# A change to a kernel

A Trainium2 kernel in raw Bass. Each change is traced through the code before it is run; then its result is given, and at the end why.

## The inputs

From the reference program:

~~~python
kernel_name = 'mk_decoder_postln_d2_seqx_r2_0e640f'
~~~

The reference program's inputs, by name, type and shape:

~~~text
x: float32 [8, 100, 512]
ctx_1024: float32 [8, 722, 512]
L0_attn_Wq: float32 [512, 512]
L0_attn_bq: float32 [512]
L0_attn_Wk: float32 [512, 512]
L0_attn_bk: float32 [512]
L0_attn_Wv: float32 [512, 512]
L0_attn_bv: float32 [512]
L0_attn_Wo: float32 [512, 512]
L0_attn_bo: float32 [512]
L0_xattn_WQ: float32 [512, 512]
L0_xattn_WK: float32 [512, 512]
L0_xattn_WV: float32 [512, 512]
L0_ffn_gate_w: float32 [512, 8]
L0_ffn_gate_b: float32 [8]
L0_ffn_w1: float32 [8, 512, 512]
L0_ffn_b1: float32 [8, 512]
L0_ffn_w2: float32 [8, 512, 512]
L0_ffn_b2: float32 [8, 512]
L0_ffn_w3: float32 [8, 512, 512]
L0_ffn_b3: float32 [8, 512]
L1_attn_Wq: float32 [512, 512]
L1_attn_Wk: float32 [512, 512]
L1_attn_Wv: float32 [512, 512]
L1_attn_Wo: float32 [512, 512]
L1_attn_W_down_kv: float32 [512, 128]
L1_attn_W_up_k: float32 [128, 512]
L1_attn_W_up_v: float32 [128, 512]
L1_xattn_Wq: float32 [1024, 512]
L1_xattn_bq: float32 [1024]
L1_xattn_Wk: float32 [1024, 512]
L1_xattn_bk: float32 [1024]
L1_xattn_Wv: float32 [1024, 512]
L1_xattn_bv: float32 [1024]
L1_xattn_Wo: float32 [512, 1024]
L1_xattn_bo: float32 [512]
L1_ffn_kernel: bfloat16 [512, 512]
L1_ffn_input_scale: float32 [1]
L1_ffn_kernel_scale: float32 [1]
L1_ffn_bias: bfloat16 [512]
~~~

## The kernel

This version passes the check below. Parts that the changes do not touch are left out, as marked.

~~~python
from contextlib import ExitStack
import numpy as np
import concourse.bass as bass
from concourse import mybir
ALU = mybir.AluOpType
ACT = mybir.ActivationFunctionType
AX = mybir.AxisListType
F32 = mybir.dt.float32
FR = mybir.dt.float32r
BF16 = mybir.dt.bfloat16
I32 = mybir.dt.int32
U32 = mybir.dt.uint32
P = 128
B, T, D = 8, 100, 512
S = 722
NH, HD = 16, 32
C = D // P
HPC = P // HD
N = B * T
HALF = N // 2
KT = -(-S // P)
LAST = S - (KT - 1) * P
HID = 1024
HC = HID // P
E = 8
# ... lines 26 to 32 stand in the diff
SPARE = E * REGION
ROWS = {"L0_attn_bq": 0, "L0_attn_bk": 1, "L0_attn_bv": 2, "L1_xattn_bq": 3, "L1_xattn_bk": 5,
        "L1_xattn_bv": 7, "L0_ffn_b1": 9, "L0_ffn_b2": 17, "L0_ffn_b3": 25}
NROWS = 33
def constants():
    f = np.float32
    theta = (f(5000.0) ** (f(-2.0) * np.arange(HD // 2, dtype=f) / f(HD))).astype(f)
    theta = np.tile(np.concatenate([theta, theta]), HPC)
    angle = (np.arange(1, T + 1, dtype=f)[None, :] * theta[:, None]).astype(f)
    rot = np.zeros((P, P), f)
    for h in range(HPC):
# ... lines 44 to 49 stand in the diff
    shrink = f(HD) ** f(-0.5)
    e = np.arange(E)
    tile = np.arange(MT)
    flat = lambda a: np.tile(np.asarray(a, f).reshape(1, -1), (P, 1))
    route = np.concatenate([
        flat(e * REGION), flat(np.tile(np.arange(REGION // P) * P, (E, 1))), flat(e[None, :] < e[:, None]),
        flat(np.tile(tile[:, None], (1, E))), flat(e), flat(P * tile)], axis=1)
# ... lines 57 to 63 stand in the diff
class Pair:
    def __init__(self, hi, lo):
        self.hi, self.lo = hi, lo
    def __getitem__(self, key):
        return Pair(self.hi[key], self.lo[key])
def times(a, b):
    return three(a.hi, a.lo, b.hi, b.lo)
# ... lines 71 to 74 left out
def program(nc, g, out):
    ctx = ExitStack()
    with ctx:
        def sb(name, shape, dt=F32, where=ctx):
            return where.enter_context(nc.sbuf_tensor(name, shape, dt))
        def pair(name, shape, where=ctx):
            return Pair(sb(name + "_hi", shape, FR, where), sb(name + "_lo", shape, FR, where))
        held = []
        def sem(name):
            held.append(nc.alloc_semaphore(name=name))
            return held[-1]
# ... lines 86 to 89 left out
        ps = ctx.enter_context(nc.psum_tensor("ps", [P, 8, 512], F32))
        ident = sb("ident", [P, P])
# ... lines 92 to 95 left out
        xT = pair("xT", [P, C, N])
# ... lines 97 to 101 left out
        def product_stage(name, jobs, banks=8, first=0):
            filled, hi_done, lo_done = sem(name + "_filled"), sem(name + "_hi"), sem(name + "_lo")
            with nc.Block() as block:
                @block.tensor
                def _(pe):
                    for n, (emit, view, *_r) in enumerate(jobs):
                        if n >= banks:
                            pe.wait_ge(lo_done, n - banks + 1)
                        emit(nc.tensor, view(ps[:, first + n % banks, :])).then_inc(filled, 1)
                @block.scalar
                def _(act):
                    for n, (emit, view, dst, bias, scale) in enumerate(jobs):
                        act.wait_ge(filled, n + 1)
                        src = view(ps[:, first + n % banks, :])
                        to = dst.hi if isinstance(dst, Pair) else dst
                        nc.scalar.activation(to, src, ACT.Identity, bias=0.0 if bias is None else bias,
                                             scale=scale).then_inc(hi_done, 1)
                @block.vector
                def _(dve):
                    for n, (emit, view, dst, bias, scale) in enumerate(jobs):
                        dve.wait_ge(hi_done, n + 1)
                        if not isinstance(dst, Pair):
                            if n:
                                dve.wait_ge(lo_done, n)
                            dve.sem_inc(lo_done, 1)
                            continue
                        src = view(ps[:, first + n % banks, :])
                        if scale != 1.0:
                            assert bias is None
                            nc.vector.scalar_tensor_tensor(dst.lo, src, scale, dst.hi.bitcast(F32),
                                                           ALU.mult, ALU.subtract).then_inc(lo_done, 1)
                        elif bias is not None:
                            nc.vector.scalar_tensor_tensor(dst.lo, src, bias, dst.hi.bitcast(F32),
                                                           ALU.add, ALU.subtract).then_inc(lo_done, 1)
                        else:
                            nc.vector.tensor_tensor(dst.lo, src, dst.hi.bitcast(F32),
                                                    ALU.subtract).then_inc(lo_done, 1)
        def tile_job(products, dst, rows=P, cols=HALF, bias=None, scale=1.0):
            return (lambda pe, bank: emit_products(pe, bank, products),
                    lambda bank: bank[0:rows, 0:cols], dst, bias, scale)
        def flip_job(blocks, dst, rows=P, cols=512, bias=None):
# ... lines 143 to 148 left out
        def turn_weight(w, dst, nrow=C, ncol=C):
            res = []
            for c in range(ncol):
                for r0 in range(0, nrow, 4):
                    rn = min(4, nrow - r0)
                    res.append(flip_job([(k * P, w[:, r0 + k, c * P:(c + 1) * P]) for k in range(rn)],
                                        dst[:, c, r0 * P:(r0 + rn) * P], cols=rn * P))
            return res
        def project(wT, src, dst, bias=None, scale=1.0, kc=C, mc=C):
            res = []
            for m in range(mc):
                for h in range(2):
                    products = []
# ... lines 162 to 164 left out
                    res.append(tile_job(products, dst[:, m, h * HALF:(h + 1) * HALF],
                                        bias=None if bias is None else bias(m), scale=scale))
            return res
        def split_stage(name, items):
            hi_done, lo_done = sem(name + "_hi"), sem(name + "_lo")
            with nc.Block() as block:
                @block.scalar
                def _(act):
                    for to, src in items:
                        nc.scalar.activation(to.hi, src, ACT.Identity).then_inc(hi_done, 1)
                @block.vector
                def _(dve):
                    for n, (to, src) in enumerate(items):
                        dve.wait_ge(hi_done, n + 1)
                        nc.vector.tensor_tensor(to.lo, src, to.hi.bitcast(F32),
                                                ALU.subtract).then_inc(lo_done, 1)
        def fold_stage(name, chunks, a_rows, b_rows, dst, b_pair=None, extras=(), extra_jobs=()):
# ... lines 182 to 190 left out
            with nc.Block() as block:
# ... lines 192 to 236 left out
                def _(pe):
                    for k in range(chunks):
# ... lines 239 to 241 left out
                        for m in range(C):
                            products = times(pa[:, s, m * P:(m + 1) * P], b_)
# ... lines 244 to 246 left out
                        for n, (column, rows_, lhs, rhs) in enumerate(extras):
                            mm = nc.tensor.matmul(ps[0:rows_, C, column:column + 1], lhs(k, ra[:, s, :], rb[:, s, :]),
                                                  rhs(k), start=(k == 0 and n == 0), stop=(k == chunks - 1),
                                                  skip_group_check=True)
# ... lines 251 to 266 left out
        def norm_stage(name, emit, residual, gain=None, turned=True, z=None, plain=None):
# ... lines 268 to 270 left out
            with nc.Block() as block:
                @block.tensor
                def _(pe):
                    def flips(b):
                        pe.wait_ge(normed, b + 1)
                        if b >= 2:
                            pe.wait_ge(lo_done if plain is None else hi_done, b - 1)
# ... lines 278 to 291 left out
                def _(dve):
                    def first(b):
# ... lines 294 to 297 left out
                        else:
                            col, rows = gain(b)
                            nc.vector.scalar_tensor_tensor(z[0:T, b % 2, :], rows, col, ps[0:T, b % 4, :],
                                                           ALU.mult, ALU.add).then_inc(aggr, 1)
# ... lines 302 to 308 left out
                    def second(b):
                        dve.wait_ge(rooted, 2 * b + 2)
                        nc.vector.tensor_scalar(x[0:T, b, :], x[0:T, b, :], mv[0:T, b, 0:1], rstd[0:T, b:b + 1],
                                                ALU.subtract, ALU.mult).then_inc(normed, 1)
# ... lines 313 to 336 left out
                def _(act):
                    if turned:
                        for b in range(B):
                            act.wait_ge(turned_s, b + 1)
                            nc.scalar.activation((xT.hi if plain is None else plain)[:, :, b * T:(b + 1) * T],
                                                 ps[:, 4 + b % 2, 0:C * T].rearrange("p (c t) -> p c t", c=C),
                                                 ACT.Identity).then_inc(hi_done, 1)
        minus_half = sb("minus_half", [P, 1])
        hid = lambda a: a.rearrange("(c p) d -> p c d", p=P)
        natural = lambda w, r=C: w.rearrange("(r p) i -> p r i", p=P)
        gw = sb("gate_w", [P, C, E])
        gb = sb("gate_b", [E, 1])
        iota8 = sb("iota8", [P, E])
        ph = ExitStack()
        cos, sin, rot = sb("cos", [P, T], F32, ph), sb("sin", [P, T], F32, ph), sb("rot", [P, P], F32, ph)
# ... lines 352 to 360 stand in the diff
        rst = ExitStack()
        raw = [sb(f"l0_raw{i}", [P, C, D], F32, rst) for i in range(3)]
        raw.append(kf[:, :, 0:D])
        causal_f = kf[0:T, 0, D:D + T]
        rows = bo_rows[0:NROWS, :]
        loads = []
        for key, at in ROWS.items():
            table = g[key]
            n = table.shape[0] if len(table.shape) == 2 else table.shape[0] // D
            if len(table.shape) == 1:
                table = table.rearrange("(r i) -> r i", i=D)
            loads.append((rows[at:at + n, :], table))
        started, cleared = sem("started"), nc.alloc_semaphore(name="rows_cleared")
        rows_dram = nc.dram_tensor("expert_rows", [SPARE + P, XW], F32).ap()
# ... lines 375 to 389 stand in the diff
            def _(sp):
                sp.wait_ge(started, 1)
                sp.dma_start(rows_dram.rearrange("(p r) c -> p r c", p=P),
                             nothing[:].unsqueeze(1).to_broadcast([P, (SPARE + P) // P, XW])).then_inc(cleared, 16)
        jobs = [flip_job([(c * NROWS, rows[:, c * P:(c + 1) * P]) for c in range(C)],
                         BT[:, :, :].rearrange("p c r -> p (c r)"), cols=C * NROWS)]
        for b in range(B):
# ... lines 397 to 400 left out
            jobs.append((emit, lambda bank: bank[:, 0:C * T].rearrange("p (c t) -> p c t", c=C),
                         xT[:, :, b * T:(b + 1) * T], None, 1.0))
        product_stage("turn_x", jobs)
        def add_bias(rows_landed, done):
            nc.gpsimd.wait_ge(rows_landed, 16)
            for b in range(B):
                nc.gpsimd.tensor_tensor(x[0:T, b, :], x[0:T, b, :], bo_rows[0:T, :], ALU.add).then_inc(done, 1)
        def attention_stage(name, q, k, v, yT, masked, decay, phase, rows_landed=None):
# ... lines 409 to 486 stand in the diff
                        return ps[0:T, r, 0:C * T].rearrange("q (c k) -> q c k", c=C)
                    def clipped(b, r):
                        dve.wait_ge(sc[r], b + 1)
                        if b >= 2:
                            dve.wait_ge(tp, at["w", b - 2, r] + 1)
                        nc.vector.tensor_scalar(E_[:, b % 2, r, :, :], raw_scores(b, r), -CLAMP, CLAMP,
                                                ALU.max, ALU.min).then_inc(clip, 1)
                    def soft(b, r):
                        e, m = E_[:, b % 2, r, :, :], mx[:, b % 2, r, :]
                        if decay is not None:
                            s = e
                            dve.wait_ge(faded, unit(b, r))
                        else:
                            s = raw_scores(b, r)
# ... lines 501 to 570 stand in the diff
                        add_bias(rows_landed, residual)
                    if decay is not None:
                        for b in range(B):
                            for r in range(HPC):
                                pool.wait_ge(clip, unit(b, r))
                                e = E_[:, b % 2, r, :, :]
                                nc.gpsimd.tensor_tensor(e, e, decay[:, :].unsqueeze(1).to_broadcast([T, C, T]),
                                                        ALU.mult).then_inc(faded, 1)
        await_stage(in_w)
        product_stage("turn_w0", turn_weight(raw[0], wq) + turn_weight(raw[1], wk) + turn_weight(raw[2], wv))
        bo0_landed, = issue_stage("in_bo0", [[(bo_rows[:], g["L0_attn_bo"].partition_broadcast(P))]])
        masked = sem("mask")
        with nc.Block() as block:
            @block.vector
# ... lines 585 to 603 stand in the diff
                "made", "biased", "swapped", "t1", "t2", "added"))
            t1, t2 = sb("rope_t1", [P, 2, HALF], F32, wst), sb("rope_t2", [P, 2, HALF], F32, wst)
            f = sb("rope_f", [P, 4, HALF], F32, wst)
            jobs = [(w, m, h, q) for w, q in ((wq, True), (wk, False)) for m in range(C) for h in range(2)]
            NQ = len(jobs) // 2
            table = lambda t: t[:, :].unsqueeze(1).to_broadcast([P, HALF // T, T])
            by_batch = lambda a: a.rearrange("p (b t) -> p b t", t=T)
            with nc.Block() as block:
                @block.tensor
                def _(pe):
# ... lines 614 to 619 left out
                    for n, (w, m, h, q) in enumerate(jobs):
                        if n >= 4:
                            pe.wait_ge(biased, n - 3)
                        products = []
                        for k in range(C):
                            products += times(w[:, k, m * P:(m + 1) * P], xT[:, k, h * HALF:(h + 1) * HALF])
                        emit_products(nc.tensor, ps[:, n % 4, 0:HALF], products).then_inc(made, 1)
# ... lines 627 to 630 left out
                def _(act):
                    for n, (w, m, h, q) in enumerate(jobs):
# ... lines 633 to 635 left out
                        nc.scalar.activation(f[:, n % 4, :], ps[:, n % 4, 0:HALF], ACT.Identity,
                                             bias=brow("L0_attn_bq" if q else "L0_attn_bk")(m)).then_inc(biased, 1)
                @block.gpsimd
                def _(pool):
                    for n in range(len(jobs)):
# ... lines 641 to 643 left out
                        nc.gpsimd.tensor_tensor(by_batch(t1[:, n % 2, :]), by_batch(f[:, n % 4, :]),
                                                table(cos_q if jobs[n][3] else cos), ALU.mult).then_inc(t1s, 1)
                @block.vector
                def _(dve):
                    for n, (w, m, h, q) in enumerate(jobs):
# ... lines 649 to 651 left out
                        nc.vector.tensor_tensor(by_batch(t2[:, n % 2, :]), by_batch(ps[:, 4 + n % 4, 0:HALF]),
                                                table(sin_q if q else sin), ALU.mult).then_inc(t2s, 1)
                        dve.wait_ge(t2s, n + 1)
                        dve.wait_ge(t1s, n + 1)
                        to = (qf if q else kf)[:, m, h * HALF:(h + 1) * HALF]
                        nc.vector.tensor_tensor(to, t1[:, n % 2, :], t2[:, n % 2, :], ALU.add).then_inc(added, 1)
# ... lines 658 to 664 stand in the diff
            (yT[:, k, b * T:(b + 1) * T], wo[:, k, :]) for k in range(C)]), x)
        ph.close()
        free_semaphores()
        def float8_steps(dst, v_, m_):
            return [
                lambda: nc.vector.tensor_scalar(m_.bitcast(I32), v_.bitcast(I32), 0x7F800000, None, ALU.bitwise_and),
                lambda: nc.vector.tensor_scalar(m_, m_, 2.0 ** -6, 1.5 * 2.0 ** 20, ALU.max, ALU.mult),
# ... lines 672 to 676 left out
        def context_stage(name, qT, aT_out, queries_share, phase, scale, rowsum=None, qbk=None,
                          rows_landed=None, beside=None):
            raw = [xf[:, :, :].rearrange("p c n -> p (c n)")[:, 0:KT * D].rearrange("p (j d) -> p j d", d=D),
# ... lines 680 to 687 left out
            landed = [sem(f"{name}_landed{i}") for i in range(2)]
            (split_hi, split_lo, split_lo_pool, used, filled, scored, peak, less, ex, sm, even, a_done, a_hi, a_lo,
             w_hi, w_lo, ready_s, summed) = (sem(f"{name}_{s}") for s in (
                 "split_hi", "split_lo", "split_lo_pool", "used", "filled", "scored", "peak", "less", "exp",
                 "sum", "even", "a_done", "a_hi", "a_lo", "w_hi", "w_lo", "copied", "rowsum"))
            zeroed, residual = sem(name + "_zeroed"), sem(name + "_residual")
            RING = 4 if queries_share else 5
            SB, AB = 5, 7
            read = [sem(f"{name}_read{i}") for i in range(RING)]
# ... lines 697 to 702 left out
            order = [("c", 0, j, part) for j in range(KT) for part in range(2)]
# ... lines 704 to 709 left out
            at = {key: n for n, key in enumerate(order)}
            bank = lambda key: at[key] % RING
            def is_read(eng, key):
                eng.wait_ge(read[bank(key)], at[key] // RING + 1)
            def lo_ready(eng, b, j):
                if j in POOL_TILES:
                    eng.wait_ge(split_lo_pool, len(POOL_TILES) * b + POOL_TILES.index(j) + 1)
                else:
                    mine = [i for i in range(KT) if i not in POOL_TILES]
                    eng.wait_ge(split_lo, len(mine) * b + mine.index(j) + 1)
            by_part = lambda t, part: t.lo if part else t.hi
            with nc.Block() as block:
# ... lines 722 to 733 left out
                def _(pe):
                    def claim(key):
                        if at[key] >= RING:
                            pe.wait_ge(read[bank(key)], at[key] // RING)
                        return ps[:, bank(key), :]
                    def turn_tile(b, j):
                        for part in range(2):
                            pe.wait_ge(split_hi, KT * b + j + 1) if part == 0 else lo_ready(pe, b, j)
                            to = claim(("c", b, j, part))
# ... lines 743 to 748 left out
                    def scores(b):
                        for j in range(KT):
                            for part in range(2):
                                is_read(pe, ("c", b, j, part))
                        if b >= 1:
                            pe.wait_ge(ready_s if queries_share else ex, b)
                        for k0, w in ((0, 512), (512, S - 512)):
                            mm = emit_products(nc.tensor, ps[0:T, SB + k0 // 512, 0:w], [
                                p for k in range(C) for p in times(qT[:, k, b * T:(b + 1) * T], ct[:, k, k0:k0 + w])])
                        mm.then_inc(scored, 1)
                    def turn_p(b):
                        pe.wait_ge(ready_s if queries_share else ex, b + 1)
                        for i, rows_, j0, j1 in PARTS:
                            to = claim(("p", b, i, 0))
# ... lines 763 to 766 left out
                    def value(b, j):
# ... lines 768 to 775 left out
                        products = times(pT[0:keys(j), j, :], cn[0:keys(j), b % 2, j, :])
# ... lines 777 to 785 left out
                    def turn_a(b):
                        for part in range(2):
                            pe.wait_ge(a_lo if part else a_hi, b + 1)
                            to = claim(("a", b, 0, part))
# ... lines 790 to 818 left out
                def _(act):
# ... lines 820 to 826 left out
                    def turned(b, js):
# ... lines 828 to 845 left out
                    def weights(b):
# ... lines 847 to 855 left out
                        for part in PARTS:
                            src = turned_p(act, b, *part)
                            _, rows_, j0, j1 = part
                            nc.scalar.activation(pT.hi[0:rows_, j0:j1, :], src, ACT.Identity).then_inc(w_hi, 1)
                    def expo(b):
                        for i in range(2):
                            is_read(act, ("p", b, i, 0))
                        nc.scalar.activation(pk[:], pk[:], ACT.Exp, scale=scale).then_inc(ex, 1)
# ... lines 864 to 871 left out
                    def out_turned(b):
                        key = ("a", b, 0, 0)
# ... lines 874 to 913 left out
                def _(dve):
# ... lines 915 to 922 left out
                    def turned(b, js):
                        for j in js:
                            key = ("c", b, j, 1)
# ... lines 926 to 929 left out
                    def peaks(b):
# ... lines 931 to 941 left out
                        for part in PARTS:
                            src = turned_p(dve, b, *part)
                            i, rows_, j0, j1 = part
# ... lines 945 to 1021 left out
        ph = ExitStack()
        wv = pair("x0_wv", [P, C, D], ph)
# ... lines 1024 to 1034 left out
        yT = xT
# ... lines 1036 to 1045 left out
        decay = sb("decay", [T, T], F32, late)
# ... lines 1047 to 1049 left out
        ph = ExitStack()
# ... lines 1051 to 1053 left out
        NL = 3
        w = sb("ffn_w", [P, 2, NL, C, D], F32, ff)
        bias = sb("ffn_bias", [P, 2, NL, D], F32, ff)
# ... lines 1057 to 1069 left out
        OWN = 8
        PER = C * N // XW
# ... lines 1072 to 1105 left out
        for key, n in (("base", E), ("steps", E * (REGION // P)), ("before", E * E), ("tile", MT * E),
                       ("expert", E), ("row", MT)):
# ... lines 1108 to 1111 left out
        with nc.Block() as block:
            CH = {}
            @block.vector
            def _(dve):
# ... lines 1116 to 1136 left out
                for b in range(B):
                    ins = nc.vector.max(m8[:, b, :], prn[:, b, :])
                step(ins)
                for b in range(B):
                    ins = nc.vector.max_index(i8[:, b, :], m8[:, b, :], prn[:, b, :])
# ... lines 1142 to 1167 left out
                tiles_of, begin, full, rank = (count[:, n, :] for n in range(1, 5))
# ... lines 1169 to 1172 left out
                step(nc.vector.tensor_tensor(square, by(tables["before"], E), across(tiles_of), ALU.mult))
                step(nc.vector.tensor_reduce(begin, square, AX.X, ALU.add))
                step(nc.vector.tensor_tensor(square, by(tables["before"], E), across(full), ALU.mult))
# ... lines 1176 to 1263 left out
        RING = 3
# ... lines 1265 to 1271 left out
        turned, kept, gated, rect, used, v_hi, v_lo = (sem("ffn_" + s) for s in (
# ... lines 1273 to 1275 left out
        with nc.Block() as block:
# ... lines 1277 to 1293 left out
            def _(pe):
                parity, need = {}, {}
                def turn(n):
                    i, l = units[n]
                    if l == 0:
                        pe.wait_ge(gathered[i], 16)
                        src = rows_of_tile(i)
                    else:
                        pe.wait_ge(added[l - 1], i + 1)
                        src = h_rows[:, l - 1, :]
                    if n >= 2:
                        pe.wait_ge(kept, n - 1)
                    for c in range(C):
                        mm = nc.tensor.transpose(ps[:, 3 + n % 2, c * P:(c + 1) * P], src[:, c * P:(c + 1) * P], ident[:, :])
                    mm.then_inc(turned, 1)
                def layer(n):
# ... lines 1310 to 1314 left out
                    pe.wait_ge(kept, n + 1)
# ... lines 1316 to 1337 left out
            def _(act):
                def keep(n):
                    i, l = units[n]
                    act.wait_ge(turned, n + 1)
                    if n >= RING:
                        before, lb = units[n - RING]
                        act.wait_ge(made[lb], before + 1)
                    nc.scalar.activation(hT[:, n % RING, :, :], ps[:, 3 + n % 2, :].rearrange("p (c t) -> p c t", c=C),
                                         ACT.Relu if l else ACT.Identity).then_inc(kept, 1)
# ... lines 1347 to 1355 left out
                nc.scalar.activation(Vn.hi[:, :], ps[0:E, 5, :], ACT.Identity).then_inc(v_hi, 1)
            @block.vector
            def _(dve):
                parity = {}
                for n, (i, l) in enumerate(units):
# ... lines 1361 to 1365 left out
                    dst = y[:, i % 2, :] if l == NL - 1 else h_rows[:, l, :]
# ... lines 1367 to 1373 left out
            def _(pool):
                for i in range(MT):
                    pool.wait_ge(gathered[i], 16)
                    nc.gpsimd.tensor_tensor(gates[:, i, :], rows_of_tile(i)[:, D:XW], mine[:, i, :],
                                            ALU.mult).then_inc(gated, 1)
        ff.close()
        norm_stage("norm2", lambda pe, bank, b: emit_products(pe, bank, [
            (indT[:, b * T:(b + 1) * T], Vn.hi[:, :]), (indT[:, b * T:(b + 1) * T], Vn.lo[:, :])]), x)
        ph.close()
        free_semaphores()
        land1 = sb("l1_land1", [P, 2 * C * D], F32, landing)
# ... lines 1385 to 1391 stand in the diff
            (rq, natural(g["L1_attn_Wq"]))]])
        qf, kf = sb("l1_q", [P, C, N], F32, ph), sb("l1_k", [P, C, N], F32, ph)
        v = sb("l1_v", [T, B, NH, VW], F32, ph)
        st1 = ExitStack()
        kv_sum = sem("kv_sum")
        with nc.Block() as block:
            @block.vector
# ... lines 1399 to 1405 stand in the diff
        chunked = lambda t: Pair(*(h[:, 0, :].rearrange("l (c d) -> l c d", c=C) for h in (t.hi, t.lo)))
        sT = pair("l1_sT", [P, C, D], st1)
        latT = pair("l1_latT", [P, 1, N], st1)
        product_stage("turn_kv", turn_weight(rk, sT))
        await_stage(in_l1b)
        split_stage("split_l1", [(pd[:, :, :], rd), (chunked(pu), ru), (chunked(pw), rw), (pq[:, :, :], rq)])
        product_stage("down", [tile_job([p for k in range(C) for p in times(sT[:, k, m * P:(m + 1) * P], pd[:, k, :])],
# ... lines 1413 to 1416 left out
        product_stage("lat", project(wd, xT, latT, mc=1) + project(pq, xT, qf, scale=scale1))
        product_stage("up", fjobs(project(pu, latT, xT, kc=1), kf) + value_jobs(latT, pw, v, kc=1))
        st1.close()
        yT = xf
        ra = land0[:].rearrange("p (c d) -> p c d", c=HC)
        rb = land1[:].rearrange("p (c d) -> p c d", c=C)
# ... lines 1423 to 1429 stand in the diff
        col = lambda key, k: BT[:, k % C, ROWS[key] + k // C:ROWS[key] + k // C + 1]
        await_stage(in_ro)
        norm_stage("norm3", lambda pe, bank, b: emit_products(pe, bank, [
            (yT[:, k, b * T:(b + 1) * T], ro[:, k, :]) for k in range(C)]), x)
        free_semaphores()
        ph.close()
# ... lines 1436 to 1448 left out
        ph = ExitStack()
# ... lines 1450 to 1465 left out
        ones = sem("ones1")
        with nc.Block() as block:
            @block.vector
            def _(dve):
                nc.vector.memset(ones_col[:].bitcast(F32), 1.0).then_inc(ones, 1)
                dve.wait_ge(*in_f8)
                nc.vector.reciprocal(sc_in[:, 1:2], sc_in[:, 0:1]).then_inc(ones, 1)
                nc.vector.reciprocal(sc_k[:, 1:2], sc_k[:, 0:1]).then_inc(ones, 1)
                nc.vector.tensor_tensor(sc_in[:, 2:3], sc_in[:, 0:1], sc_k[:, 0:1], ALU.mult).then_inc(ones, 1)
                nc.vector.memset(uz.hi[:].bitcast(F32), 0.0).then_inc(ones, 1)
                nc.vector.memset(uz.lo[:].bitcast(F32), 0.0).then_inc(ones, 1)
# ... lines 1477 to 1485 left out
        def qbk_stage():
            row = sb("x1_row", [1, N], F32, st1)
            made, kept = sem("qbk_made"), sem("qbk_kept")
            with nc.Block() as block:
                @block.tensor
                def _(pe):
# ... lines 1492 to 1495 left out
                    pe.wait_ge(kept, 2)
# ... lines 1497 to 1500 left out
                def _(act):
                    for h in range(2):
                        act.wait_ge(made, h + 1)
                        nc.scalar.activation(row[0:1, h * HALF:(h + 1) * HALF], ps[0:1, h, 0:HALF], ACT.Identity,
                                             bias=bb[0:1, 0:1]).then_inc(kept, 1)
                    act.wait_ge(made, 3)
                    nc.scalar.activation(qbk[:, :], ps[0:T, 2, 0:B], ACT.Identity).then_inc(kept, 1)
# ... lines 1508 to 1510 left out
        yT = xT
# ... lines 1512 to 1546 left out
        with nc.Block() as block:
            @block.scalar
            def _(act):
# ... lines 1550 to 1556 left out
                for b in range(B):
                    act.wait_ge(tps, b + 1)
                    bank = ps[:, b % 2, :].bitcast(BF16)
# ... lines 1560 to 1588 left out
            def _(pe):
                for b in range(B):
# ... lines 1591 to 1595 left out
                    bank = ps[:, b % 2, :].bitcast(BF16)
# ... lines 1597 to 1648 left out
~~~

## The check

Each version is built for the chip and then run in the instruction-level simulator with its race detector on. The run must end, and the outputs must be finite and agree with the reference within bounds. A version can fail by a data race, a semaphore race, a deadlock, NaN or inf, wrong values, a read of memory that it has not written, or a refusal by the build. The simulator fills memory that was never written with NaN and refuses most reads of bytes that still belong to an earlier tile.

## Change 1, to the kernel above

~~~diff
--- before.py
+++ after.py
@@ -26,7 +26,7 @@
 LAT = 128
 EPS = 1e-5
 CLAMP = 10000.0
-VW = HD + 1
+VW = HD
 XW = D + E
 REGION = 896
 MT = 20
@@ -44,6 +44,9 @@
         for d in range(HD // 2):
             rot[h * HD + d + HD // 2, h * HD + d] = -1.0
             rot[h * HD + d, h * HD + d + HD // 2] = 1.0
+    lane, head = np.arange(P), np.arange(C)
+    picks = np.broadcast_to(lane[None, None, :HD] % HPC == head[None, :, None], (P, C, HD)).astype(f)
+    spreads = (lane[:, None, None] == lane[None, None, :] // HD * HD + head[None, :, None]).astype(f)
     q = np.arange(T)
     causal = np.where(q[None, :] <= q[:, None], 0.0, -1e30).astype(f)
     decay = np.exp(f(-0.01 * 0.01) * np.abs(q[:, None] - q[None, :]).astype(f)).astype(f)
@@ -57,7 +60,7 @@
     earlier = (np.arange(T)[:, None] < np.arange(T)[None, :]).astype(f)
     return {"route": route, "earlier": earlier, "ident": np.eye(P, dtype=f), "cos": np.cos(angle), "sin": np.sin(angle), "rot": rot,
             "cos_q": (np.cos(angle) * shrink).astype(f), "sin_q": (np.sin(angle) * shrink).astype(f),
-            "causal": causal, "decay": decay,
+            "picks": picks, "spreads": spreads, "causal": causal, "decay": decay,
             "iota8": np.tile(np.arange(E, dtype=f), (P, 1))}
 def three(aH, aL, bH, bL):
     return [(aH, bH), (aH, bL), (aL, bH)]
@@ -352,9 +355,11 @@
         causal = sb("causal", [T, C, T], FR, ph)
         cos_q, sin_q = sb("cos_q", [P, T], F32, ph), sb("sin_q", [P, T], F32, ph)
         wo = sb("l0_wo", [P, C, D], F32, ph)
+        picks, spreads = sb("picks0", [P, C, HD], F32, ph), sb("spreads0", [P, C, P], F32, ph)
         qf, kf = sb("q_roped", [P, C, N], F32, ph), sb("k_roped", [P, C, N], F32, ph)
         yT = xf
         v = sb("l0_v", [T, B, NH, VW], F32, ph)
+        one_row, bv_row, bv_raw = sb("one_row", [1, T], FR, ph), pair("bv_row", [1, D], ph), sb("bv_raw", [1, D], F32, ph)
         nothing = sb("nothing", [P, XW], F32, ph)
         wst = ExitStack()
         wq, wk, wv = (pair("l0_" + n, [P, C, D], wst) for n in ("wq", "wk", "wv"))
@@ -375,15 +380,16 @@
         in_x, in_w, in_rest = issue_stage("in_start", [
             [(ident[:], g["ident"])] + loads + [(x[0:T, b, :], g["x"][b]) for b in range(B)],
             [(raw[i][:], natural(g["L0_attn_" + key])) for i, key in enumerate(("Wq", "Wk", "Wv"))],
-            [(causal_f, g["causal"]), (cos[:], g["cos"]), (sin[:], g["sin"]), (cos_q[:], g["cos_q"]), (sin_q[:], g["sin_q"]), (rot[:], g["rot"]),
+            [(causal_f, g["causal"]), (picks[:], g["picks"]), (spreads[:], g["spreads"]), (cos[:], g["cos"]), (sin[:], g["sin"]), (cos_q[:], g["cos_q"]), (sin_q[:], g["sin_q"]), (rot[:], g["rot"]),
              (raw[3], natural(g["L0_attn_Wo"])), (gw[:], g["L0_ffn_gate_w"].rearrange("(c p) e -> p c e", p=P)),
-             (gb[:], g["L0_ffn_gate_b"].unsqueeze(1)), (iota8[:], g["iota8"])]])
+             (gb[:], g["L0_ffn_gate_b"].unsqueeze(1)),
+             (bv_raw[:], g["L0_attn_bv"].unsqueeze(0)), (iota8[:], g["iota8"])]])
         with nc.Block() as block:
             @block.vector
             def _(dve):
                 nc.vector.memset(nothing[:], 0.0).then_inc(started, 1)
                 nc.vector.memset(minus_half[:], -0.5).then_inc(started, 1)
-                nc.vector.memset(v[:, :, :, HD:], 1.0).then_inc(started, 1)
+                nc.vector.memset(one_row[:].bitcast(F32), 1.0).then_inc(started, 1)
                 dve.wait_ge(*in_x)
                 nc.vector.tensor_copy(identR[:], ident[:]).then_inc(started, 1)
             @block.sync
@@ -409,78 +415,97 @@
             E_ = sb(name + "_e", [T, 2, HPC, C, T], F32, phase)
             mx = sb(name + "_mx", [T, 2, HPC, C], F32, phase)
             aT = sb(name + "_aT", [T, 2, HPC, C, T], F32, phase)
-            rec = sb(name + "_rec", [T, 2, NH], F32, phase)
-            y = sb(name + "_y", [T, 2, NH, HD], F32, phase)
+            rec = sb(name + "_rec", [P, 2, T], F32, phase)
+            share = sb(name + "_share", [P, 2, C, T], F32, phase)
             sc = [sem(f"{name}_scores{r}") for r in range(HPC)]
-            clip, faded, red, sub, ex, tp, kept, pv, rc, yn, residual = (sem(f"{name}_{s}") for s in (
-                "clip", "decayed", "max", "less", "exp", "turned", "kept", "values", "reciprocal", "y", "residual"))
+            (clip, faded, red, sub, ex, tp, kept, pv, summed, rc, spread, shared, yn, residual) = (
+                sem(f"{name}_{s}") for s in (
+                    "clip", "decayed", "max", "less", "exp", "turned", "kept", "values", "sums", "reciprocal",
+                    "spread", "shared", "y", "residual"))
             freed = clip if decay is not None else sub
+            BY_ACT = (1, 3) if decay is None else tuple(range(HPC))
+            HALVES = ((0, 1), (2, 3)) if decay is None else (tuple(range(HPC)),)
+            by_dve = [r for r in range(HPC) if r not in BY_ACT]
+            def exp_free(eng, b, r):
+                if masked and r in BY_ACT:
+                    eng.wait_ge(ex, unit(b, r))
+                else:
+                    eng.wait_ge(freed, unit(b, r) if decay is not None else len(by_dve) * b + by_dve.index(r) + 1)
             order = []
             for b in range(B):
-                order += [("w", b, r) for r in range(HPC)] + ([("y", b - 1, 0)] if b else [])
-            order.append(("y", B - 1, 0))
+                order += [("w", b, r) for r in range(HPC)] + ([("s", b - 1, 0)] if b else [])
+            order.append(("s", B - 1, 0))
             at = {key: n for n, key in enumerate(order)}
             bank = lambda key: ps[:, 4 + at[key] % 2, 0:C * T]
             unit = lambda b, r: HPC * b + r + 1
+            def ring_free(eng, key):
+                if at[key] >= 2:
+                    eng.wait_ge(kept, at[key] - 1)
             with nc.Block() as block:
                 @block.tensor
                 def _(pe):
-                    def scores(b):
-                        for r in range(HPC):
+                    def scores(b, rs):
+                        for r in rs:
                             if b >= 1:
-                                pe.wait_ge(freed, unit(b - 1, r))
+                                exp_free(pe, b - 1, r)
                             if masked:
                                 nc.tensor.matmul(ps[0:T, r, 0:C * T], identR[0:T, 0:T],
                                                  causal[:, :, :].rearrange("q c k -> q (c k)"),
                                                  start=True, stop=False, skip_group_check=True)
                         for c in range(C):
-                            for r in range(HPC):
+                            for r in rs:
                                 lanes = slice(r * HD, (r + 1) * HD)
                                 mm = nc.tensor.matmul(ps[0:T, r, c * T:(c + 1) * T],
                                                       q[lanes, c, b * T:(b + 1) * T], k[lanes, c, b * T:(b + 1) * T],
                                                       start=not masked, stop=True, skip_group_check=True)
                                 if c == C - 1:
                                     mm.then_inc(sc[r], 1)
-                    def turn(b):
-                        for r in range(HPC):
-                            n = at["w", b, r]
+                    def turn(b, rs):
+                        for r in rs:
+                            key = ("w", b, r)
                             pe.wait_ge(ex, unit(b, r))
-                            if n >= 2:
-                                pe.wait_ge(kept, n - 1)
+                            ring_free(pe, key)
                             for c in range(C):
-                                mm = nc.tensor.transpose(bank(("w", b, r))[0:T, c * T:(c + 1) * T],
+                                mm = nc.tensor.transpose(bank(key)[0:T, c * T:(c + 1) * T],
                                                          E_[:, b % 2, r, c, :], ident[0:T, 0:T])
                             mm.then_inc(tp, 1)
                     def values(b):
+                        pe.wait_ge(kept, at["w", b, HPC - 1] + 1)
                         if b >= 1:
                             pe.wait_ge(yn, b)
-                        for r in range(HPC):
-                            pe.wait_ge(kept, at["w", b, r] + 1)
-                            for c in range(C):
-                                h = c * HPC + r
-                                mm = nc.tensor.matmul(ps[0:T, 6 + h // 8, h % 8 * VW:(h % 8 + 1) * VW],
-                                                      aT[:, b % 2, r, c, :], v[:, b, h, :], start=True, stop=True,
+                        for c in range(C):
+                            for r in range(HPC):
+                                mm = nc.tensor.matmul(ps[r * HD:(r + 1) * HD, 6, c * T:(c + 1) * T],
+                                                      v[:, b, c * HPC + r, :], aT[:, b % 2, r, c, :],
+                                                      start=True, stop=True, skip_group_check=True)
+                        mm.then_inc(pv, 1)
+                        if b >= 1:
+                            pe.wait_ge(rc, b)
+                        for c in range(C):
+                            for r in range(HPC):
+                                mm = nc.tensor.matmul(ps[r * HD:(r + 1) * HD, 7, 0:T], picks[0:T, c, :],
+                                                      aT[:, b % 2, r, c, :], start=c == 0, stop=c == C - 1,
                                                       skip_group_check=True)
-                        mm.then_inc(pv, 1)
-                    def turn_y(b):
-                        n = at["y", b, 0]
-                        pe.wait_ge(yn, b + 1)
-                        pe.wait_ge(kept, n - 1)
+                        mm.then_inc(summed, 1)
+                    def shares(b):
+                        key = ("s", b, 0)
+                        pe.wait_ge(rc, b + 1)
+                        ring_free(pe, key)
                         for c in range(C):
-                            mm = nc.tensor.transpose(
-                                bank(("y", b, 0))[:, c * T:(c + 1) * T],
-                                y[:, b % 2, c * HPC:(c + 1) * HPC, :].rearrange("t h d -> t (h d)"),
-                                ident[0:T, 0:T])
+                            mm = nc.tensor.matmul(bank(key)[:, c * T:(c + 1) * T], spreads[:, c, :], rec[:, b % 2, :],
+                                                  start=True, stop=True, skip_group_check=True)
                         mm.then_inc(tp, 1)
-                    scores(0)
+                    for rs in HALVES:
+                        scores(0, rs)
                     for b in range(B):
-                        if b + 1 < B:
-                            scores(b + 1)
-                        turn(b)
+                        for rs in HALVES:
+                            if b + 1 < B:
+                                scores(b + 1, rs)
+                            turn(b, rs)
                         if b >= 1:
-                            turn_y(b - 1)
+                            shares(b - 1)
                         values(b)
-                    turn_y(B - 1)
+                    shares(B - 1)
                 @block.vector
                 def _(dve):
                     def raw_scores(b, r):
@@ -501,70 +526,79 @@
                             dve.wait_ge(sc[r], b + 1)
                             if b >= 2:
                                 dve.wait_ge(tp, at["w", b - 2, r] + 1)
+                        if r in BY_ACT:
+                            nc.vector.tensor_reduce(m, s, AX.X, ALU.max, negate=True).then_inc(red, 1)
+                            return
                         nc.vector.tensor_reduce(m, s, AX.X, ALU.max).then_inc(red, 1)
                         dve.wait_ge(red, unit(b, r))
                         nc.vector.tensor_tensor(e, s, m.unsqueeze(2).to_broadcast([T, C, T]),
                                                 ALU.subtract).then_inc(sub, 1)
-                    def softmax(b):
-                        if decay is None:
-                            for r in range(HPC):
-                                soft(b, r)
-                            return
-                        clipped(b, 0)
-                        for r in range(HPC):
-                            if r + 1 < HPC:
+                    def inverse(b):
+                        dve.wait_ge(summed, b + 1)
+                        if b >= 2:
+                            dve.wait_ge(tp, at["s", b - 2, 0] + 1)
+                        nc.vector.reciprocal(rec[:, b % 2, :], ps[:, 7, 0:T]).then_inc(rc, 1)
+                    def outputs(b):
+                        dve.wait_ge(kept, at["s", b, 0] + 1)
+                        dve.wait_ge(pv, b + 1)
+                        nc.vector.tensor_tensor(yT[:, :, b * T:(b + 1) * T],
+                                                ps[:, 6, 0:C * T].rearrange("p (c t) -> p c t", c=C),
+                                                share[:, b % 2, :, :], ALU.mult).then_inc(yn, 1)
+                    def softmax(b, rs):
+                        for r in rs:
+                            if decay is not None and r + 1 < HPC:
                                 clipped(b, r + 1)
                             soft(b, r)
-                    def outputs(b):
-                        o = ps[0:T, 6:8, 0:8 * VW].rearrange("q i (h d) -> q i h d", h=8)
-                        half = lambda t: t.rearrange("q (i h) -> q i h", i=2)
-                        dve.wait_ge(pv, b + 1)
-                        nc.vector.reciprocal(half(rec[:, b % 2, :]).unsqueeze(3), o[:, :, :, HD:HD + 1]).then_inc(rc, 1)
-                        dve.wait_ge(rc, b + 1)
-                        if b >= 2:
-                            dve.wait_ge(tp, at["y", b - 2, 0] + 1)
-                        nc.vector.tensor_tensor(
-                            y[:, b % 2, :, :].rearrange("q (i h) d -> q i h d", i=2), o[:, :, :, 0:HD],
-                            half(rec[:, b % 2, :]).unsqueeze(3).to_broadcast([T, 2, 8, HD]), ALU.mult).then_inc(yn, 1)
-                    softmax(0)
+                    def begin(b):
+                        if decay is not None:
+                            clipped(b, 0)
+                        softmax(b, (0,))
+                    begin(0)
+                    softmax(0, range(1, HPC))
                     for b in range(B):
                         if b + 1 < B:
-                            softmax(b + 1)
-                        outputs(b)
+                            begin(b + 1)
+                        if b >= 1:
+                            outputs(b - 1)
+                        if b + 1 < B:
+                            softmax(b + 1, range(1, HPC))
+                        inverse(b)
+                    outputs(B - 1)
                 @block.scalar
                 def _(act):
-                    def expo(b):
-                        for r in range(HPC):
-                            act.wait_ge(sub, unit(b, r))
+                    def expo(b, rs):
+                        for r in rs:
                             e = E_[:, b % 2, r, :, :]
-                            nc.scalar.activation(e, e, ACT.Exp).then_inc(ex, 1)
-                    def keep(b):
-                        if b >= 2:
-                            act.wait_ge(pv, b - 1)
-                        for r in range(HPC):
-                            key = ("w", b, r)
-                            act.wait_ge(tp, at[key] + 1)
-                            nc.scalar.activation(aT[:, b % 2, r, :, :],
-                                                 bank(key)[0:T, :].rearrange("p (c t) -> p c t", c=C),
-                                                 ACT.Identity).then_inc(kept, 1)
-                    def keep_y(b):
-                        key = ("y", b, 0)
+                            if r in BY_ACT:
+                                act.wait_ge(red, unit(b, r))
+                                for c in range(C):
+                                    src = e[:, c, :] if decay is not None else ps[0:T, r, c * T:(c + 1) * T]
+                                    ins = nc.scalar.activation(e[:, c, :], src, ACT.Exp, bias=mx[:, b % 2, r, c:c + 1])
+                                ins.then_inc(ex, 1)
+                            else:
+                                act.wait_ge(sub, len(by_dve) * b + by_dve.index(r) + 1)
+                                nc.scalar.activation(e, e, ACT.Exp).then_inc(ex, 1)
+                    def keep(key):
+                        kind, b, r = key
                         act.wait_ge(tp, at[key] + 1)
-                        src, to = bank(key).rearrange("p (c t) -> p c t", c=C), yT[:, :, b * T:(b + 1) * T]
-                        if bias_of is None:
-                            nc.scalar.activation(to, src, ACT.Identity).then_inc(kept, 1)
-                            return
-                        for c in range(C):
-                            ins = nc.scalar.activation(to[:, c, :], src[:, c, :], ACT.Identity, bias=bias_of(c))
-                        ins.then_inc(kept, 1)
-                    expo(0)
+                        rows_ = T if kind == "w" else P
+                        if kind == "w" and b >= 2 and r == 0:
+                            act.wait_ge(summed, b - 1)
+                        if kind == "s" and b >= 2:
+                            act.wait_ge(yn, b - 1)
+                        to = aT[:, b % 2, r, :, :] if kind == "w" else share[:, b % 2, :, :]
+                        nc.scalar.activation(to, bank(key)[0:rows_, :].rearrange("p (c t) -> p c t", c=C),
+                                             ACT.Identity).then_inc(kept, 1)
+                    expo(0, range(HPC))
                     for b in range(B):
-                        keep(b)
-                        if b >= 1:
-                            keep_y(b - 1)
-                        if b + 1 < B:
-                            expo(b + 1)
-                    keep_y(B - 1)
+                        for rs in HALVES:
+                            for r in rs:
+                                keep(("w", b, r))
+                            if rs is HALVES[-1] and b >= 1:
+                                keep(("s", b - 1, 0))
+                            if b + 1 < B:
+                                expo(b + 1, rs)
+                    keep(("s", B - 1, 0))
                 @block.gpsimd
                 def _(pool):
                     if rows_landed is not None:
@@ -585,19 +619,22 @@
             def _(dve):
                 dve.wait_ge(*in_rest)
                 nc.vector.tensor_copy(causal[:], causal_f.unsqueeze(1).to_broadcast([T, C, T])).then_inc(masked, 1)
-        def value_jobs(srcT, w, dst, kc=C):
+        def value_jobs(srcT, w, dst, kc=C, plus=()):
             res = []
             for b in range(B):
                 products = []
                 for k in range(kc):
                     products += times(srcT[:, k, b * T:(b + 1) * T], w[:, k, :])
+                products += plus
                 def emit(pe, bank, products=products):
                     return emit_products(pe, bank.rearrange("q h d -> q (h d)"), products)
                 res.append((emit, lambda bank: bank[0:T, :].rearrange("q (h d) -> q h d", h=NH),
                             dst[:, b, :, 0:HD], None, 1.0))
             return res
+        split_stage("split_bv", [(bv_row[:, :], bv_raw[:, :])])
         brow = lambda key, extra=0: (lambda m: BT[:, m, ROWS[key] + extra:ROWS[key] + extra + 1])
-        product_stage("qkv0", turn_weight(raw[3], wo) + value_jobs(xT, wv, v))
+        product_stage("qkv0", turn_weight(raw[3], wo) + value_jobs(
+            xT, wv, v, plus=[(one_row[:, :], bv_row.hi[:, :]), (one_row[:, :], bv_row.lo[:, :])]))
         rst.close()
         def rope_stage():
             made, biased, swapped, t1s, t2s, added = (sem("rope_" + s) for s in (
@@ -658,7 +695,6 @@
         rope_stage()
         wst.close()
         att = ExitStack()
-        bias_of = brow("L0_attn_bv")
         attention_stage("att0", qf, kf, v, yT, True, None, att, bo0_landed[0])
         att.close()
         norm_stage("norm0", lambda pe, bank, b: emit_products(pe, bank, [
@@ -1385,7 +1421,9 @@
         rq = landed_part(land1, 0, D)
         rd, ru, rw = (landed_part(land1, C * D + i * C * P, P) for i in range(3))
         ph = ExitStack()
+        picks, spreads = sb("picks1", [P, C, HD], F32, ph), sb("spreads1", [P, C, P], F32, ph)
         in_l1b, = issue_stage("in_l1b", [[
+            (picks[:], g["picks"]), (spreads[:], g["spreads"]),
             (rd, g["L1_attn_W_down_kv"].rearrange("(c p) l -> p c l", p=P)),
             (ru, g["L1_attn_W_up_k"].rearrange("l (c d) -> l c d", c=C)),
             (rw, g["L1_attn_W_up_v"].rearrange("l (c d) -> l c d", c=C)),
@@ -1399,7 +1437,6 @@
             def _(dve):
                 dve.wait_ge(*in_l1)
                 nc.vector.tensor_tensor(rk, rk, rv, ALU.add).then_inc(kv_sum, 1)
-                nc.vector.memset(v[:, :, :, HD:], 1.0).then_inc(kv_sum, 1)
         pd, wd = pair("l1_pd", [P, C, LAT], st1), pair("l1_wd", [P, C, LAT], st1)
         pu, pw = pair("l1_pu", [P, 1, D], st1), pair("l1_pw", [P, 1, D], st1)
         pq = pair("l1_pq", [P, C, D], st1)
@@ -1423,7 +1460,6 @@
         ro = sb("l1_ro", [P, C, D], F32, ph)
         in_ro, in_x1 = issue_stage("in_x1", [[(ro[:], natural(g["L1_attn_Wo"]))], [(rb, natural(g["L1_xattn_Wo"])), (ra, hid(g["L1_xattn_Wv"]))]])
         att = ExitStack()
-        bias_of = None
         attention_stage("att1", qf, kf, v, yT, False, decay, att)
         att.close()
         PIECE = C * D // B
~~~

### Trace

1. Hunks in order.
   - VW goes from 33 to 32.
   - Constants `picks` and `spreads` are added.
   - New SBUF tiles `picks`, `spreads`, `one_row`, `bv_row`, `bv_raw`.
   - `in_start` gains three loads, and the memset of ones into `v` becomes one into `one_row`.
   - `attention_stage` changes its `rec` and adds `share`. PE halves are added, values are transposed in bank 6, sums go to bank 7, and shares go to ring banks 4 and 5. DVE gets `begin`/`inverse`/`outputs`, ACT gets `expo`/`keep` by halves, and semaphores `summed`, `spread`, `shared` appear.
   - `value_jobs` gains `plus`, and `split_bv` is added.
   - `bias_of` is removed twice.
   - Layer 1 gets its own `picks` and `spreads`, and loses its memset of `v`.

2. Constants. `picks[p,c,d]` is 1 where d % 4 == c. `spreads[j,c,m]` is 1 where j == m//32*32 + c; its shape broadcasts to (128, 4, 128). Bank 7 row r*32+d therefore holds the sum of head c = d % 4, lane group r. The spread matmul takes row r*32+c, where c % 4 == c. The maths is consistent: the output at partition r*32+d, chunk c, belongs to head c*4+r, the feature layout that the old transpose of `y` gave.

3. Are the accumulation groups in bank 7 safe? The loop runs c outside and r inside, with `start=c == 0`. Each r writes its own 32 partitions. The Trainium skill's PSUM page states that a first matmul clears bits per bank and quadrant, so the start of r=1 leaves r=0 alone. All 128 rows of `ps[:, 7, 0:T]` are written before `reciprocal`. Bank 6 uses single matmuls with start and stop, so nothing there accumulates.

4. Bias row. `bv_raw` lands with `in_rest`, and the mask block waits `dve.wait_ge(*in_rest)` before `split_bv` is issued. `split_bv` fills `bv_row.hi` and `.lo`. `one_row` is memset in the first vector block. The products are [1,T] by [1,512] in FR, accumulated with the others. The attention weights sum to one, so adding the bias to v equals adding it at the end. Closed, given that a Block joins its engines; its code is not printed.

5. Space. New phase tiles cost 512 + 2048 + 400 + 4096 + 2048 bytes, `v` gives back 512, and `share` replaces `y` (3200 against 4096). The total cannot be formed from the printed lines.

6. PSUM release of score banks in att0 (`BY_ACT = (1, 3)`, `by_dve = [0, 2]`). For r=1, PE waits `ex` at unit(b-1,1). ACT's exponent comes after `red`, so both readers are finished. For r=2, b-1=0, PE waits `sub` ≥ 2*0+1+1 = 2, the second subtraction. Both match the producers' orders. Reuse of `E_` and `mx` is guarded by `dve.wait_ge(tp, at["w", b - 2, r] + 1)`, and ACT inherits that through `red`.

7. Ring numbering: w0 takes 0..3, w1 takes 4..7, ("s",0,0) takes 8, w2 takes 9..12, ("s",1,0) takes 13. PE emits turn(0), values(0), turn(1), shares(0), values(1), which agrees. ACT's `keep` order is w00..w03, w10..w13, s0, which agrees as well. The counter `kept` therefore identifies the right item.

8. Do the new orders of DVE and ACT fit each other in att0? First trip, b=0.
   - DVE runs begin(0) and softmax(0, 1..3), so `red` = 4 and `sub` = 2. It then runs begin(1), skips outputs, runs softmax(1, 1..3), so `red` = 8 and `sub` = 4, and runs inverse(0).
   - ACT runs expo(0, all), so `ex` = 4, then keep w00, w01, expo(1,(0,1)), keep w02, w03, expo(1,(2,3)). `kept` = 4 and `ex` = 8.
   - PE supplies scores(1, ...) and turn(0, ...), then values(0), which raises `pv` and `summed`, so inverse(0) gives `rc` = 1.
   
   Trip 0 completes.

9. Trip b=1 in att0.
   - DVE runs `begin(b + 1)`, that is begin(2). With `decay` None this is only `softmax(b, (0,))`, hence soft(2,0). `red` becomes 9 and `sub` 5. The next line is `outputs(b - 1)`, that is outputs(0), whose first instruction is `dve.wait_ge(kept, at["s", b, 0] + 1)`, a wait for `kept` ≥ 9.
   - ACT in the first half (0,1) runs keep(w10) and keep(w11), so `kept` = 6. `rs is HALVES[-1]` is false, so the share is not kept here. It then runs expo(2,(0,1)). For r=0 it waits `sub` ≥ 5, which is met. For r=1, in `BY_ACT`, it runs `act.wait_ge(red, unit(b, r))` with unit(2,1) = 4*2+1+1 = 10.
   - `red` stands at 9. The increment to 10 is soft(2,1), in `softmax(b + 1, range(1, HPC))`, which stands after outputs(0) in the vector stream.

10. Can anything else raise `kept` to 9 or `red` to 10? All increments of `kept` printed are in ACT's `keep`, and the seventh to ninth (w12, w13, s0) stand behind ACT's wait. All increments of `red` are in DVE's `soft`. PE increments neither. The streams run in order, so DVE waits for ACT at 9 and ACT waits for DVE at 10. The cycle depends on no timing.

11. Does att1 have the same cycle? There `HALVES` is one tuple, so `rs is HALVES[-1]` holds and keep(("s",0,0)) precedes expo(2, ...). DVE in begin(2) needs `clip` and `faded` only. The cycle is absent there, but att0 runs first.

12. Brief remainder: `values(1)` waits `yn` ≥ 1 and is behind the same block. The unused `spread` and `shared` only take semaphores. The reads of bank 6 and 7 by DVE follow `pv` and `summed`, and PE's rewrite of bank 7 follows `rc`, so no race shows before the stall.

13. Forecast: the arithmetic and the PSUM guards hold, and a build refusal for space cannot be shown. The stall at batch 1 of att0, DVE on `kept` ≥ 9 against ACT on `red` ≥ 10, is certain on every schedule, so a deadlock is expected first.

Verdict before the run: it deadlocks (chance of passing: 3 in 100).

### Result

The version deadlocked.

~~~text
DeadlockException: Deadlock detected!
simulate(): machine quiescent with 33 timeline(s) still parked — deadlock:
  core 0 I-1228: parked on SemWait { wait: SyncWait { sync_type: semaphore, id: 134, ant_name: Some("att0_kept"), wait_mode: sem_ge_imm, wait_value: Some(7), wait_reg: None }, receive_overhead_ns: 29 }
  core 0 I-1817: parked on SemWait { wait: SyncWait { sync_type: semaphore, id: 134, ant_name: Some("att0_kept"), wait_mode: sem_ge_imm, wait_value: Some(9), wait_reg: None }, receive_overhead_ns: 11 }
  core 0 I-1996: parked on SemWait { wait: SyncWait { sync_type: semaphore, id: 130, ant_name: Some("att0_max"), wait_mode: sem_ge_imm, wait_value: Some(10), wait_reg: None }, receive_overhead_ns: 8 }
[cut]
~~~

## Trying a fix

Steps 9 and 10 found this fault. I-1817 is DVE's `att0_kept` ≥ 9 in `outputs(0)`, I-1996 ACT's `att0_max` ≥ 10; I-1228 is PE's `kept` ≥ 7 in `shares(0)`. The rest is cut. `outputs(b - 1)` must follow the remaining `softmax` calls.

~~~diff
--- before.py
+++ after.py
@@ -559,8 +559,8 @@
                         if b + 1 < B:
                             begin(b + 1)
+                        if b + 1 < B:
+                            softmax(b + 1, range(1, HPC))
                         if b >= 1:
                             outputs(b - 1)
-                        if b + 1 < B:
-                            softmax(b + 1, range(1, HPC))
                         inverse(b)
                     outputs(B - 1)
~~~

In batch 1 `red` reaches 12 before DVE waits for `kept` ≥ 9, so ACT passes to w12, w13 and the share. The moved softmax needs scores and turns that PE issues before `values(1)`, the first user of the delayed `yn`. In att1 `shares(0)` needs only `rc` ≥ 1. No count or space changes, and the build already passed. A race or wrong value behind the stall remains the risk. Chance of passing: 86 in 100.

The patched version passed the check.

The patch cures the fault: all batches of both attention stages passed, though not on a chip. It gives up the early `outputs(b - 1)`, also in `att1`, which had no cycle. "must follow the remaining `softmax` calls" is too strong: following `softmax(b + 1, (1,))` would do (not run). "`shares(0)` needs only `rc` ≥ 1" is false: `ring_free` also waits `kept` ≥ 7. `spread` and `shared` stay unused.

## Why change 1 failed

In-order streams deadlock when their waits close a cycle: with two streams, each waits for an increment that stands behind the other's wait. The rule comes from the code's waits; the Trainium skill's PSUM page calls the ScalarE and VectorE queues strict FIFO. Before the change, Vector's `outputs` waited on `pv`, `rc` and `tp` and never on `kept`, and it ran after the whole `softmax(b + 1)`. A chip would hang too (not run).

The trace in hindsight. The forecast was right, by the real cause, and steps 9 and 10 decided it. The message's `kept` ≥ 7 fits `shares(0)` (8 - 1), which step 12 left unspecified.

Step 11 is false in "needs `clip` and `faded` only". In `att1`, `clipped(2, 0)` and `clipped(2, 1)` wait `sc[r]` ≥ 3 and `tp` ≥ 1 and 2. `soft(2, 0)` waits `faded`; `clip` is waited on by the Pool stream and, as `freed`, by TensorE, not by Vector there.

Step 4 rested on the join of a Block that is not printed. Step 5 formed no total; the run shows that the build accepted the space. The failing run did not reach the later batches; the patched version ran them, and the check found no race and no wrong value there.

To carry over. When the order of waits or increments changes in any engine's stream, write out the streams that wait on each other with semaphore values, for the first and last trips and a steady one. A wait may need an increment that stands behind another stream's wait; check that such waits never close a cycle.
